# A change to a kernel

A Trainium2 kernel in raw Bass. Each change is traced through the code before it is run; then its result is given, and at the end why.

## The inputs

From the reference program:

~~~python
kernel_name = 'mk_decoder_postln_d2_seqx_r4_3dfd7f'
~~~

The reference program's inputs, by name, type and shape:

~~~text
x: float32 [4, 512, 512]
ctx_2048: float32 [4, 512, 512]
L0_attn_W_in: float32 [512, 1536]
L0_attn_b_in: float32 [1536]
L0_attn_W_out: float32 [512, 512]
L0_attn_b_out: float32 [512]
L0_attn_gamma: float32 [512]
L0_attn_beta: float32 [512]
L0_ffn_gate_w: float32 [512, 64]
L0_ffn_gate_proj_w: float32 [64, 512, 192]
L0_ffn_up_proj_w: float32 [64, 512, 192]
L0_ffn_down_proj_w: float32 [64, 192, 512]
L1_attn_w_qkv: float32 [1536, 512]
L1_attn_b_qkv: float32 [1536]
L1_attn_w_out: float32 [512, 512]
L1_attn_b_out: float32 [512]
L1_xattn_w: float32 [512]
L1_xattn_u: float32 [512]
L1_ffn_gate_weight: float32 [128, 512]
L1_ffn_gate_up_proj: float32 [48, 384, 512]
L1_ffn_down_proj: float32 [48, 512, 192]
L1_ffn_old_to_new: int32 [128]
~~~

## The kernel

This version passes the check below. Parts that the changes do not touch are left out, as marked.

~~~python
from contextlib import ExitStack
import concourse.bass as bass
from concourse import mybir
ALU = mybir.AluOpType
ACT = mybir.ActivationFunctionType
AX = mybir.AxisListType
F32 = mybir.dt.float32
F32R = mybir.dt.float32r
BF16 = mybir.dt.bfloat16
I32 = mybir.dt.int32
U32 = mybir.dt.uint32
P = 128
B, S, D = 4, 512, 512
# ... lines 14 to 16 left out
KC = D // P
# ... lines 18 to 32 left out
ROUND = 2 * NF
# ... lines 34 to 40 left out
LOADS0 = (7 + KC, 5)
# ... lines 42 to 51 left out
    def wait(self, n=None):
        self.eng.wait_ge(self.sem, self.base + (self.n if n is None else n))
def settle(eng, passed):
    eng.sem_inc(passed, 1)
def alloc(nc, ctx):
    def sb(name, shape, dt=F32):
        return ctx.enter_context(nc.sbuf_tensor(name, shape, dt))
# ... lines 59 to 73 left out
def clear_rows(sp, rows, zero, sem):
    sp.dma_start(rows.rearrange("(j p) n -> p j n", p=P),
                 zero[:, :].unsqueeze(1).to_broadcast([P, TILES + 1, D])).then_inc(sem, 16)
class Roots:
    def __init__(self, nc, asked, there, before):
        self.nc, self.asked, self.there, self.before = nc, asked, there, before
# ... lines 80 to 111 left out
def layernorm_act(nc, dst, src, rstd, shift, ready, tiles=BT):
    for j in range(tiles):
        nc.scalar.activation(dst[:, j, :], src[:, j, :], ACT.Identity, bias=shift[:, j:j + 1], scale=rstd[:, j:j + 1]).then_inc(ready, 1)
def scaled_blocks(nc, dst, src, scale, ready):
    for n in range(16):
        nc.scalar.activation(dst[:, n, :], src[:, n, :], ACT.Copy, scale=scale[:, n:n + 1]).then_inc(ready, 1)
# ... lines 118 to 131 left out
def mixer_one(nc, d, s):
    ctx = ExitStack()
    with ctx:
        sb, ps, sem = alloc(nc, ctx)
# ... lines 136 to 200 left out
        tb = ps("tb", [P, 2, 512])
# ... lines 202 to 206 left out
        s_wi, s_w = s["weights"]
        s_set = sem("constants_set")
# ... lines 209 to 248 left out
        NI, NW = LOADS0
# ... lines 250 to 253 left out
        def _(sp):
# ... lines 255 to 258 left out
            sp.sem_inc(s_x2f, 1)
            load_x(0)
            for dst, src in ((s["ident"], "ident"), (gamma, "gamma"), (beta, "beta"),
                             (bkv[0:1, 0:2 * D], "bkv"), (bkv[32:33, 0:2 * D], "bkv"), (bkv[0:1, 2 * D:], "bout0"), (bkv[32:33, 2 * D:], "bout0")):
                sp.dma_start(dst if src in ("bkv", "bout0") else dst[:], d[src]).then_inc(s_wi, 16)
            for kc in range(KC):
                sp.dma_start(w_raw[kc], d["w_in"][:, kc, :]).then_inc(s_wi, 16)
            for dst, src in ((cos, "cos"), (sin, "sin"), (bq, "bq"), (w_out, "w_out"), (gate, "gate")):
                sp.dma_start(dst[:], d[src]).then_inc(s_w, 16)
            load_ct(0)
            sp.wait_ge(s_empty, 3)
            sp.wait_ge(s_set, 6)
# ... lines 271 to 274 left out
            def step(b, a, more):
# ... lines 276 to 281 left out
                if b is not None:
# ... lines 283 to 287 left out
                    sp.sem_inc(s_x2f, 1)
# ... lines 289 to 295 left out
        def _(pool):
            pool.sem_inc(s_free, 1)
            nc.gpsimd.iota(s["iot"][:, :], [[1, COLS0 * P]], base=0, channel_multiplier=0,
                           allow_small_or_imprecise_dtypes=True).then_inc(passed, 1)
            nc.gpsimd.memset(s["ones"][:, :], 1.0).then_inc(s_set, 1)
            nc.gpsimd.iota(iotax[:, :, :], [[1, E0], [0, BT * TOPK]], base=0, channel_multiplier=0,
                           allow_small_or_imprecise_dtypes=True).then_inc(s_set, 1)
            nc.gpsimd.iota(tokf[:, :], [[P, BT]], base=-S, channel_multiplier=1,
                           allow_small_or_imprecise_dtypes=True).then_inc(s_set, 1)
# ... lines 305 to 307 left out
            nc.gpsimd.memset(zero[:, :], 0.0).then_inc(s_set, 1)
            nc.gpsimd.memset(one[:, :].bitcast(F32), 1.0).then_inc(s_set, 1)
            nc.gpsimd.memset(bkv_s[:, :].bitcast(F32), 0.0).then_inc(s_set, 1)
            nc.gpsimd.memset(s["macc0"][:, :], 0.0).then_inc(s_set, 1)
            nc.gpsimd.iota(s["tcol"][:, :], [[P, COLS0]], base=0, channel_multiplier=1,
                           allow_small_or_imprecise_dtypes=True).then_inc(s_set, 1)
            pool.wait_ge(s_set, 8)
            for name, op in (("tri", ALU.is_gt), ("trii", ALU.is_ge)):
                nc.gpsimd.affine_select(out=s[name][:, :], in_=s["ones"][:, :], pattern=[[1, P]], compare_op=op, fill=0.0,
                                        base=0, channel_multiplier=-1).then_inc(s_set, 1)
            pool.wait_ge(s_w, 16 * NW)
            def step(b, a, more):
                if b is not None and a is not None:
# ... lines 321 to 325 left out
                    pool.sem_inc(s_free, 1)
# ... lines 327 to 332 left out
        def _(act):
# ... lines 334 to 338 left out
            act.wait_ge(s_wi, 16 * NI)
            act.wait_ge(s_set, 10)
            for kc in range(KC):
                nc.scalar.copy(w_h[:, kc, :], w_raw[kc]).then_inc(s_set, 1)
            def transposed(a):
                for kc in range(KC):
# ... lines 345 to 347 left out
                    nc.scalar.activation(xnT_raw[kc % 2], tp[:, kc % 2, :], ACT.Identity, bias=beta[:, kc:kc + 1],
                                         scale=gamma[:, kc:kc + 1]).then_inc(s_xTe, 1)
# ... lines 350 to 358 left out
            def doubled(a, b):
# ... lines 360 to 362 left out
                for j in range(BT):
                    nc.scalar.activation(res[:, j, :], xb[:, j, :], ACT.Copy, scale=2.0).then_inc(s_rin, 1)
            def drained(b):
# ... lines 366 to 372 left out
                def normed_rows(j):
                    act.wait_ge(c_n3, b * N1 + j + 1)
                    nc.scalar.activation(x2[:, j, :], x1[:, j, :], ACT.Identity, bias=stats[2][3][:, j:j + 1],
                                         scale=stats[2][2][:, j:j + 1]).then_inc(s_x2, 1)
                def turned_rows(j):
                    act.wait_ge(s_x2p, b * KC + j + 1)
                    nc.scalar.copy(x2T[:, :, j * P:(j + 1) * P], tb[:, j % 2, :].rearrange("p (k m) -> p k m", m=P)).then_inc(s_x2e, 1)
# ... lines 380 to 402 left out
            def step(b, a, more):
# ... lines 404 to 418 left out
                if b is not None:
                    for k in range(KC):
                        act.wait_ge(s_xqp, b * KC + k + 1)
                        nc.scalar.copy(xqT[:, k, :], tb[:, k % 2, :]).then_inc(s_xqe, 1)
# ... lines 423 to 433 left out
                if b is not None:
                    for kc in range(KC):
                        act.wait_ge(s_x2p, b * KC + kc + 1)
                        nc.scalar.copy(x2T[:, kc, :], tb[:, kc % 2, :]).then_inc(s_x2e, 1)
# ... lines 438 to 449 left out
        def _(dve):
            dve.wait_ge(s_set, 9)
# ... lines 452 to 456 left out
            def split_bias():
                dve.wait_ge(s_wi, 16 * NI)
# ... lines 459 to 462 left out
            def split_w():
                for kc in range(KC):
                    dve.wait_ge(s_set, 10 + kc + 1)
# ... lines 466 to 550 left out
            def quantise(b):
# ... lines 552 to 562 left out
                nc.vector.tensor_tensor(scr[:, :, :], scr[:, :, :], sx[:, :].unsqueeze(2).to_broadcast([P, 16, P]), ALU.mult).then_inc(s_xq, 1)
                assert c.n == 10, c.n
            def context_added(b, j):
                dve.wait_ge(s_cp, b * BT + j + 1)
                nc.vector.tensor_tensor(x1[:, j, :], tb[:, j % 2, :], x1[:, j, :], ALU.add).then_inc(s_ca, 1)
# ... lines 568 to 572 left out
            def route_rows(c, js, logits):
# ... lines 574 to 586 left out
                dve.sem_inc(s_exin, 1)
# ... lines 588 to 597 left out
                dve.sem_inc(s_mask, 1)
# ... lines 599 to 613 left out
            def weights_taken(c, js):
# ... lines 615 to 622 left out
                dve.sem_inc(s_idx, 1)
# ... lines 624 to 647 left out
            def quantise_rows(c, j):
# ... lines 649 to 670 left out
                nc.vector.tensor_tensor(sj, sj, sc.unsqueeze(2).to_broadcast([P, KC, P]), ALU.mult).then_inc(s_xq, 1)
# ... lines 672 to 734 left out
            def step(b, a, more):
                if a is not None and b is None:
                    split_xnT(a)
                    dve.wait_ge(s_w, 16 * NW)
# ... lines 739 to 770 left out
        def _(pe):
            pe.wait_ge(s_wi, 16 * NI)
            pe.wait_ge(s_set, 9)
# ... lines 774 to 798 left out
            def context(b, j):
                if j >= 2:
                    pe.wait_ge(s_ca, b * BT + j - 1)
                for k in range(KC):
                    i = nc.tensor.matmul(tb[:, j % 2, :], xqT[:, k, j * P:(j + 1) * P],
# ... lines 804 to 816 left out
            def drained(b):
                def rows_transposed(src, bank, done, taken, j):
                    if j >= 2:
                        pe.wait_ge(taken, b * KC + j - 1)
                    for k in range(KC):
                        i = nc.tensor.transpose(bank[:, j % 2, k * P:(k + 1) * P], src(k), ident[:, :])
# ... lines 823 to 833 left out
                def normed(j):
                    pe.wait_ge(s_x2, b * BT + j + 1)
                    rows_transposed(lambda k: x2[:, j, k * P:(k + 1) * P], tb, s_x2p, s_x2e, j)
# ... lines 837 to 869 left out
            def step(b, a, more):
# ... lines 871 to 885 left out
                if b is not None:
                    transposed(lambda j, k: scr[:, j * KC + k, :], tb, s_xq, 1, s_xqp, s_xqe, b)
# ... lines 888 to 903 left out
                if a is not None:
                    pe.wait_ge(s_qa, a * KC + KC)
                    if b is None:
                        pe.wait_ge(s_w, 16 * NW)
# ... lines 908 to 911 left out
                if b is not None:
                    transposed(lambda j, k: x2[:, j, k * P:(k + 1) * P], tb, s_x2, BT, s_x2p, s_x2e, b)
# ... lines 914 to 930 left out
def experts(nc, d, s, which):
# ... lines 932 to 937 left out
    with ctx:
        sb, ps, sem = alloc(nc, ctx)
# ... lines 940 to 980 left out
        yp = ps(f"yp{which}", [P, 2, 512])
# ... lines 982 to 1004 left out
        s_y = sem("down_product")
        s_ye = sem("y_taken")
# ... lines 1007 to 1015 left out
        def steps_used(eng):
            eng.wait_ge(s_tab, 1)
# ... lines 1018 to 1023 stand in the diff
                e = sp.value_load(listed[0:1, bass.ds(r, 1)], min_val=0, max_val=ne - 1)
                sp.dma_start(wgu[:, n * KC:(n + 1) * KC, :], wgu_d[bass.ds(e * P, P), :, :]).then_inc(s_wt, 16)
# ... lines 1026 to 1032 left out
            with sp.Fori(1, -(-ne // NR)) as g:
                for n in range(NR):
                    with sp.If(g * NR + n < n_listed):
                        sp.wait_ge(s_gl, (g - 1) * NR + (n + 1))
                        settle(sp, passed)
# ... lines 1038 to 1050 stand in the diff
            pool.wait_ge(s_lot, SCAT)
            pool.wait_ge(s_cd, 3)
            for k in range(cols):
# ... lines 1054 to 1062 left out
            def scatter_add(t):
                if t >= 2:
                    pool.wait_ge(s_add[t % 2], (t // 2) * 16)
                pool.wait_ge(s_ye, t + 3)
# ... lines 1067 to 1085 left out
                pool.wait_ge(s_add[n], n_steps * (8 * G))
            for q in range(G):
                pool.wait_ge(s_g[q], n_steps * 16 + (32 if q < LEAD - G else 16))
# ... lines 1089 to 1095 stand in the diff
                nc.scalar.copy(xT_h[:, q, :], tpx[:, q, :]).then_inc(s_xTh, 1)
            def silu(t, q):
                act.wait_ge(s_gu, t + 1)
# ... lines 1099 to 1102 left out
            def weighted(g, q, peeled):
                act.wait_ge(s_y, g * G + q + 2)
                if not peeled:
                    act.wait_ge(s_add[q % 2], g * (8 * G) + (q // 2) * 16 - 16)
                nc.scalar.activation(ysb[:, q, :], yp[:, q % 2, :], ACT.Copy, scale=wts[:, bass.ds(g * G + q, 1)]).then_inc(s_ye, 1)
# ... lines 1108 to 1124 left out
        def _(dve):
            c = Count(dve, c_dve, 0)
            dve.wait_ge(s_cp, 1)
            top = float(TOK)
            c.done(nc.vector.tensor_scalar(cnt[:, :], tpx[0:ne, 0, 0:1], top, float(P - 1), ALU.min, ALU.add))
# ... lines 1130 to 1138 left out
            dve.sem_inc(s_cd, 1)
            dve.wait_ge(s_cp, 2)
            c.done(nc.vector.tensor_copy(endc[:, :], tpx[0:ne, 1, 0:2]))
            c.done(nc.vector.tensor_scalar(used[:, 1:2], gu[0:1, 0, 0:1], float(G - 1), float(G), ALU.add, ALU.max))
# ... lines 1143 to 1150 left out
            dve.sem_inc(s_cd, 1)
            dve.wait_ge(s_cp, 3)
            c.done(nc.vector.tensor_copy(listed[:, 0:ne], gu[0:1, 1, 0:ne]))
            for k in range(cols):
                c.done(nc.vector.tensor_tensor(blk[:, k, 1:2], tcol[:, k:k + 1], tph[:, k, 1:2], ALU.subtract))
                c.wait()
                c.done(nc.vector.scalar_tensor_tensor(blk[:, k, 0:1], tph[:, k, 0:1], float(reg // P), blk[:, k, 1:2], ALU.mult, ALU.add))
                c.wait()
                c.done(nc.vector.tensor_scalar(blki[:, k:k + 1], blk[:, k, 0:1], float(ne * reg // P), None, ALU.min))
                c.wait()
            dve.sem_inc(s_cd, 1)
# ... lines 1162 to 1165 left out
            for k in range(1, AHEAD + 1):
                c.wait()
                c.done(nc.vector.scalar_tensor_tensor(wordf[:, 0:cols * P - AHEAD], first[:, k:cols * P - AHEAD + k], float(RANKS // 2 << k),
# ... lines 1169 to 1176 left out
            dve.sem_inc(s_cd, 1)
# ... lines 1178 to 1182 left out
            dve.sem_inc(s_tab, 1)
# ... lines 1184 to 1230 left out
            with dve.Fori(0, steps) as g:
                with dve.If(g < n_steps):
                    r, f = ranks(dve, g * G + 3, G + 1)
                    for q in range(G):
                        split_xT(g * G + q + 3, (q + 3) % 2)
                        dve.wait_ge(s_y, g * G + q + 1)
# ... lines 1237 to 1239 left out
                        split_weights(r[q + 1], f[q + 1], 1)
                        split_hT(g * G + q + 1, (q + 1) % 2)
# ... lines 1242 to 1248 stand in the diff
            nc.tensor.matmul(tpx[0:ne, 1, 0:1], s["trii"][0:ne, 0:ne], nt[:, 0:1], start=True, stop=True)
            nc.tensor.matmul(tpx[0:ne, 1, 1:2], tri[0:ne, 0:ne], some16[:, 0:1], start=True, stop=True)
# ... lines 1251 to 1254 left out
            nc.tensor.matmul(gu[0:1, 1, ne:ne + cols * P], some16[:, 0:1], past[:, :], start=True, stop=True)
            for k in range(cols):
# ... lines 1257 to 1262 stand in the diff
                i = nc.tensor.transpose(tpx[:, 1, k * P:(k + 1) * P], lot[:, k, :, 1].bitcast(F32), ident[:, :])
            i.then_inc(s_cp, 1)
# ... lines 1265 to 1282 left out
            def down(t, q, r):
                pe.wait_ge(s_hTl, t + 1)
                pe.wait_ge(s_dl, r * 2 + 2)
                pe.wait_ge(s_ye, t + 1)
                n = r % NB
                upper, lower, rest = (w[:, bass.ds(n, 1), :].rearrange("p a n -> p (a n)") for w in (wd_h, wd_l, wd_r))
                nc.tensor.matmul(yp[:, q, :], hT_h[:, q, 0:P], upper, start=True, stop=False)
                nc.tensor.matmul(yp[:, q, :], hT_l[:, q, 0:P], upper, start=False, stop=False)
                nc.tensor.matmul(yp[:, q, :], hT_h[:, q, 0:P], lower, start=False, stop=False)
                nc.tensor.matmul(yp[:, q, :], hT_h[:, q, P:2 * P], rest, start=False, stop=False)
                nc.tensor.matmul(yp[:, q, :], hT_l[:, q, P:2 * P], rest, start=False, stop=True).then_inc(s_y, 1)
# ... lines 1294 to 1308 left out
def kept_experts(nc, d, s):
# ... lines 1310 to 1312 left out
    with ctx:
        sb, ps, sem = alloc(nc, ctx)
# ... lines 1315 to 1335 left out
        yp = ps("ypk", [P, 2, 512])
# ... lines 1337 to 1356 left out
        s_y = sem("down_product")
        s_ye = sem("y_taken")
# ... lines 1359 to 1380 left out
        def _(pool):
# ... lines 1382 to 1389 left out
            def scatter_add(t):
                if t >= 2:
                    pool.wait_ge(s_add[t % 2], (t // 2) * 16)
                pool.wait_ge(s_ye, t + 3)
# ... lines 1394 to 1409 left out
        def _(act):
            act.sem_inc(s_ye, 2)
# ... lines 1412 to 1416 left out
            def down_upper(g, n, reused):
                act.wait_ge(s_wt[n % 2], (g * (NF // 2) + n // 2) * 48 + 48)
                if reused:
                    act.wait_ge(s_y, g * ROUND + (2 * n + 3 - ROUND))
# ... lines 1421 to 1439 left out
            def weighted(g, q, reused):
                act.wait_ge(s_y, g * ROUND + q + 2)
# ... lines 1442 to 1444 left out
                nc.scalar.activation(ysb[0:m, q % G, :], yp[0:m, q % 2, :], ACT.Copy,
                                     scale=wts[0:m, bass.ds(g * ROUND + q, 1)]).then_inc(s_ye, 1)
# ... lines 1447 to 1475 left out
        def _(dve):
# ... lines 1477 to 1521 left out
            dve.sem_inc(s_tab, 1)
# ... lines 1523 to 1526 left out
            dve.sem_inc(s_tab, 1)
# ... lines 1528 to 1535 left out
        def _(pe):
            pe.sem_inc(s_y, 1)
# ... lines 1538 to 1551 left out
            def gate_up(g, n):
                pe.wait_ge(s_xTl, g * ROUND + 2 * n + 2)
                pe.wait_ge(s_gl, g * NF + n + 1)
                for c, (bank, at) in enumerate(((0, 0), (0, CAP), (1, 0))):
# ... lines 1556 to 1560 left out
            def down(g, n):
                pe.wait_ge(s_hl, g * (4 * NF) + 4 * n + 4)
                pe.wait_ge(s_dl, g * (2 * NF) + 2 * n + 2)
                for q in (2 * n, 2 * n + 1):
                    m = IR if q % 2 else P
                    at = slice(P, CAP) if q % 2 else slice(0, P)
                    out = yp[0:m, q % 2, :]
                    pe.wait_ge(s_ye, g * ROUND + q + 1)
# ... lines 1569 to 1572 left out
                    nc.tensor.matmul(out, h_l[:, n % 2, 1, at], wd_r[:, n, :], start=False, stop=True).then_inc(s_y, 1)
# ... lines 1574 to 1584 left out
def mixer_two(nc, d, s):
    ctx = ExitStack()
    with ctx:
        sb, ps, sem = alloc(nc, ctx)
        w_h = sb("wqk_wvo_h", [P, KC, 2 * D], F32R)
        w_l = sb("wqk_wvo_l", [P, KC, 2 * D], F32R)
# ... lines 1591 to 1597 stand in the diff
        o2n16 = sb("o2n16", [P, EOLD], BF16)
        iota16 = sb("iota16", [P, EOLD, BT * TOPK], BF16)
        o2nx = sb("o2nx", [P, EOLD, BT * TOPK], BF16)
# ... lines 1601 to 1619 left out
        a2, e2, aa = (s[n] for n in ("a2", "e2", "aa"))
# ... lines 1621 to 1625 left out
        x5, x5T = aa, ee
        hotold = a2[:, :, :].rearrange("p k n -> p (k n)").bitcast(BF16)[:, 0:BT * TOPK * EOLD].rearrange("p (e n) -> p e n", n=BT * TOPK)
        hot = a2[:, :, :].rearrange("p k n -> p (k n)").bitcast(BF16)[:, 0:BT * TOPK * E1].rearrange("p (e n) -> p e n", n=BT * TOPK)
        halves = [e2[:, :, :].rearrange("p k n -> p (k n)").bitcast(BF16)[:, lo:lo + BT * TOPK * w].rearrange("p (e n) -> p e n", e=w)
                  for lo, w in ((0, EOLD // 2), (BT * TOPK * EOLD // 2, EOLD // 4), (0, EOLD // 8))]
        where = e2[:, :, :].rearrange("p k n -> p (k n)")[:, 0:BT * TOPK * E1].rearrange("p (e n) -> p e n", n=BT * TOPK)
        wqT, wkT, wvT, wo = a2, e2, aa, p1[:, :, 1:S + 1]
        lg = e2[:, :, :].rearrange("p k n -> p (k n)")[:, BT * TOPK * E1:].rearrange("p (j e) -> p j e", e=EOLD)
# ... lines 1634 to 1649 left out
        tb = ps("tb3", [P, 2, 512])
        lgp = tb[:, 0, :].rearrange("p (j e) -> p j e", e=EOLD)
        posp = tp[:, 1, 0:BT * E1].rearrange("p (j e) -> p j e", e=E1)
        s_wi, s_w = s["weights"]
        s_set = sem("constants_set")
# ... lines 1655 to 1670 left out
        s_fold = sem("weights_folded")
# ... lines 1672 to 1689 left out
        s_idx = sem("slots_ready")
        s_scat = s["scattered"][1]
        s_in, s_ct, s_rin, s_op, s_st, s_x5f, s_free, s_zero = s["mixer"]
# ... lines 1693 to 1699 stand in the diff
        done2 = (B * N2, B * N2, (B - 1) * N2 + BT)
        DN3, DR3 = done2[2] + (B - 1) * N2, 2 * (B - 1) + BT
        KRT, KSL = 20, 17
        @block.sync
        def _(sp):
# ... lines 1705 to 1710 left out
            for dst, src in ((wo, "wo1"), (gate, "gate1")):
                sp.dma_start(dst[:], d[src]).then_inc(s_w, 16)
            sp.dma_start(bout[:, :], d["bout1"].to_broadcast([P, D])).then_inc(s_w, 16)
            sp.dma_start(o2ni[:, :], d["o2n"].to_broadcast([P, EOLD])).then_inc(s_w, 16)
            load_ct(0)
            sp.wait_ge(s_empty, 3)
            sp.wait_ge(s_set, 7)
# ... lines 1718 to 1721 left out
            def step(b, a, more):
# ... lines 1723 to 1728 left out
                if b is not None:
# ... lines 1730 to 1738 left out
                    sp.sem_inc(s_x5f, 1)
# ... lines 1740 to 1742 left out
        def _(pool):
# ... lines 1744 to 1747 left out
            nc.gpsimd.iota(iota16[:, :, :], [[1, EOLD], [0, BT * TOPK]], base=0, channel_multiplier=0,
                           allow_small_or_imprecise_dtypes=True).then_inc(s_set, 1)
            nc.gpsimd.iota(iotax[:, :, :], [[1, E1], [0, BT * TOPK]], base=0, channel_multiplier=0,
                           allow_small_or_imprecise_dtypes=True).then_inc(s_set, 1)
            nc.gpsimd.iota(tokf[:, :], [[P, BT]], base=-S, channel_multiplier=1,
                           allow_small_or_imprecise_dtypes=True).then_inc(s_set, 1)
# ... lines 1754 to 1756 left out
            nc.gpsimd.memset(zero[:, :], 0.0).then_inc(s_set, 1)
            nc.gpsimd.memset(s["macc1"][:, :], 0.0).then_inc(s_set, 1)
            nc.gpsimd.memset(one[:, :].bitcast(F32), 1.0).then_inc(s_set, 1)
            nc.gpsimd.memset(vb[:, :].bitcast(F32), 0.0).then_inc(s_set, 1)
            pool.wait_ge(s_set, 7)
            for n in range(1, B):
                add_odd_tiles(n)
            for b in range(B - 1):
# ... lines 1765 to 1768 left out
                if b < B - 2:
                    pool.wait_ge(s_scat, b * (16 * BT * TOPK) + 16 * BT * TOPK)
                    pool.sem_inc(s_free, 1)
            pool.wait_ge(s_zero, 128)
            for j in range(BT - 1):
# ... lines 1774 to 1776 left out
                if j == 0:
                    pool.wait_ge(s_scat, (B - 1) * (16 * BT * TOPK))
                    pool.sem_inc(s_free, 1)
        @block.scalar
        def _(act):
            act.wait_ge(s_set, 7)
            def folded(done, ic, bank, at, scale):
                act.wait_ge(s_fold, done + ic + 1)
                nc.scalar.activation(w_h[:, ic, at:at + D], bank, ACT.Copy, scale=scale).then_inc(s_set, 1)
            def biased(a, n):
                act.wait_ge(s_qp, a * KC + n + 1)
                nc.scalar.activation(qT[:, n, :], mm[:, n, :], ACT.Identity, bias=cg[:, n:n + 1]).then_inc(s_qe, 1)
            def row_terms(a):
                act.wait_ge(s_r, a + 1)
                nc.scalar.activation(rr[:, :], tp[:, 0, 0:BT], ACT.Identity, bias=cg[:, 2 * KC:2 * KC + 1]).then_inc(s_re, 1)
# ... lines 1792 to 1799 left out
            def averaged(a):
                for k in range(KC):
                    act.wait_ge(s_x4p, a * KC + k + 1)
                    nc.scalar.copy(kk[:, k, :], tb[:, k % 2, :]).then_inc(s_x4e, 1)
            def root(n, b):
                roots[n].give(act, b, stats[n][2][:, :])
            def normed(n, c_n, b, base, dst, src, ready):
                act.wait_ge(c_n, (b + 1) * N2 + done2[n])
                layernorm_act(nc, dst, src, stats[n][2], stats[n][3], ready)
            def step(b, a, more):
                if a is not None and b is None:
                    root(0, 0)
# ... lines 1812 to 1819 stand in the diff
                    kept(a)
                    for n in range(KC):
                        biased(a, n)
                    row_terms(a)
                if a is not None:
                    for j in range(BT):
                        act.wait_ge(s_mx, a * BT + j + 1)
                        nc.scalar.activation(pr[:, j, :], mm[:, j, :], ACT.Exp, bias=mx[:, j:j + 1], scale=-1.0,
                                             accum_out=sums[:, j:j + 1]).then_inc(s_pe, 1)
                if b is not None:
                    for n, t in enumerate((a2, e2, ee)):
                        act.wait_ge(s_arg, b * NARG + KC + n)
                        nc.scalar.activation(t[:, :, :], t[:, :, :], ACT.Exp).then_inc(s_exp, 1)
                if a is not None:
                    if b is None:
                        for ic in range(KC):
                            folded(KC + 1, ic, tb[:, ic % 2, :], D, 1.0)
# ... lines 1837 to 1842 left out
                if b is not None:
                    act.wait_ge(s_arg, b * NARG + NARG)
                    nc.scalar.activation(inv[:, :, :], a2[:, :, :], ACT.Ln).then_inc(s_exp, 1)
                    act.wait_ge(s_exp, b * 5 + 4)
                    nc.scalar.activation(inv[:, :, :], inv[:, :, :], ACT.Exp, scale=-1.0).then_inc(s_exp, 1)
# ... lines 1848 to 1856 left out
                if b is not None and a is None:
# ... lines 1858 to 1861 left out
                    def normed_rows(j):
                        act.wait_ge(c_n3, DN3 + j + 1)
                        nc.scalar.activation(x5[:, j, :], x4[:, j, :], ACT.Identity, bias=shift[:, j:j + 1],
                                             scale=rstd[:, j:j + 1]).then_inc(s_x5, 1)
# ... lines 1866 to 1889 left out
                if b is not None:
                    for kc in range(KC):
                        act.wait_ge(s_x5p, b * KC + kc + 1)
                        nc.scalar.copy(x5T[:, kc, :], tb[:, kc % 2, :]).then_inc(s_x5e, 1)
# ... lines 1894 to 1909 left out
        def _(dve):
            for t, val in ((o1, -1e38), (p1, 0.0), (q1, 0.0)):
                nc.vector.memset(t[:, :, 0:1], val).then_inc(s_dset, 1)
            dve.sem_inc(s_idx, 1)
            dve.wait_ge(s_set, 7)
# ... lines 1915 to 1925 left out
            def split_folded(first, bank, at, scale):
                for ic in range(KC):
                    dve.wait_ge(s_set, first + ic + 1)
                    nc.vector.scalar_tensor_tensor(w_l[:, ic, at:at + D], bank(ic), scale, w_h[:, ic, at:at + D].bitcast(F32),
                                                   ALU.mult, ALU.subtract).then_inc(s_dset, 1)
# ... lines 1931 to 1959 left out
            def scan_args(b):
                c = Count(dve, c_av, b * KAV)
                for k in range(KC):
                    dve.wait_ge(s_x4e, b * KC + k + 1)
                    c.done(nc.vector.tensor_tensor_scan(o1[:, k, 1:S + 1], dec[:, k:k + 1].to_broadcast([P, S]), kk[:, k, :],
                                                        -1e38, ALU.add, ALU.max))
                c.wait()
                for k in range(KC):
                    nc.vector.scalar_tensor_tensor(a2[:, k, :], o1[:, k, 0:S], dec[:, k:k + 1], o1[:, k, 1:S + 1],
                                                   ALU.add, ALU.subtract).then_inc(s_arg, 1)
                nc.vector.tensor_tensor(e2[:, :, :], kk[:, :, :], o1[:, :, 1:S + 1], ALU.subtract).then_inc(s_arg, 1)
                for k in range(KC):
                    c.done(nc.vector.scalar_tensor_tensor(ee[:, k, :], kk[:, k, :], bon[:, k:k + 1], o1[:, k, 0:S],
# ... lines 1973 to 1976 left out
            def scan_sums(b):
# ... lines 1978 to 1981 left out
                c.done(nc.vector.tensor_tensor(ev2, e2[:, :, :], ct[:, :, :], ALU.mult))
                for k in range(KC):
                    c.done(nc.vector.tensor_tensor_scan(q1[:, k, 1:S + 1], a2[:, k, :], e2[:, k, :], 0.0, ALU.mult, ALU.add))
                c.wait()
                for k in range(KC):
                    c.done(nc.vector.tensor_tensor_scan(p1[:, k, 1:S + 1], a2[:, k, :], ev2[:, k, :], 0.0, ALU.mult, ALU.add))
                c.wait()
                assert c.n == KSC - KAR, c.n
            def average(b, following):
                c = Count(dve, c_av, b * KAV + KSC)
                dve.wait_ge(s_exp, b * 5 + 3)
                nc.vector.tensor_tensor(a2[:, :, :], q1[:, :, 0:S], ee[:, :, :], ALU.add).then_inc(s_arg, 1)
                c.done(nc.vector.tensor_tensor(e2[:, :, :], ee[:, :, :], ct[:, :, :], ALU.mult))
                c.wait()
                c.done(nc.vector.tensor_tensor(e2[:, :, :], e2[:, :, :], p1[:, :, 0:S], ALU.add))
# ... lines 1997 to 2000 left out
                c.done(nc.vector.tensor_tensor(a2[:, :, :], a2[:, :, :], inv[:, :, :], ALU.mult))
                c.wait()
                c.done(nc.vector.scalar_tensor_tensor(inv[:, :, :], a2[:, :, :], 2.0, inv[:, :, :], ALU.subtract, ALU.mult))
                c.wait()
                c.done(nc.vector.scalar_tensor_tensor(kk[:, :, :], e2[:, :, :], -1.0, inv[:, :, :], ALU.mult, ALU.mult))
                c.wait()
                dve.sem_inc(s_yy, 1)
                assert c.n == KAV - KSC, c.n
            def norm3(b):
                c = Count(dve, c_n3, b * N2 + done2[2])
                dve.wait_ge(s_x4, b * BT + BT)
                for j in range(BT):
                    dve.wait_ge(s_yp, b * BT + j + 1)
                    nc.vector.tensor_tensor(x4[:, j, :], x4[:, j, :], tb[:, j % 2, :], ALU.add).then_inc(s_ya, 1)
# ... lines 2015 to 2017 left out
            def route_rows(c, js, logits, at):
                rows = slice(js[0] * TOPK, (js[-1] + 1) * TOPK)
                nj = len(js)
                c.done(nc.vector.tensor_tensor(lg[:, js[0]:js[-1] + 1, :], logits, gone[:, :].unsqueeze(1).to_broadcast([P, nj, EOLD]), ALU.add))
# ... lines 2022 to 2032 left out
                c.done(nc.vector.tensor_tensor(ej, vj, vj[:, :, 0:1].to_broadcast([P, nj, TOPK]), ALU.subtract))
                c.wait()
                dve.sem_inc(s_exin, 1)
# ... lines 2036 to 2039 left out
                c.done(nc.vector.tensor_tensor(old, iota16[:, :, 0:nr], e816[:, rows].unsqueeze(1).to_broadcast([P, EOLD, nr]), ALU.is_equal))
# ... lines 2041 to 2043 left out
                src = old
                with nc.allow_low_precision("one number below 128 and zeros"):
                    for t in halves:
                        w = src.shape[1] // 2
                        c.done(nc.vector.tensor_tensor(t[:, :, at:at + nr], src[:, 0:w, :], src[:, w:2 * w, :], ALU.add))
                        c.wait()
                        src = t[:, :, at:at + nr]
                c.done(nc.vector.tensor_reduce(en[:, rows], src.rearrange("p e n -> p n e"), AX.X, ALU.add))
# ... lines 2052 to 2054 left out
                c.done(nc.vector.tensor_tensor(hot[:, :, rows], iotax[:, :, rows], en16[:, rows].unsqueeze(1).to_broadcast([P, E1, nj * TOPK]),
# ... lines 2056 to 2061 left out
                dve.sem_inc(s_mask, 1)
            def slots_rows(c, js, positions, slot, pair):
                rows = slice(js[0] * TOPK, (js[-1] + 1) * TOPK)
                nj = len(js)
                c.done(nc.vector.tensor_tensor(where[:, :, rows].rearrange("p e (j k) -> p e j k", k=TOPK),
                                               hot[:, :, rows].rearrange("p e (j k) -> p e j k", k=TOPK),
                                               positions.rearrange("p j e -> p e j").unsqueeze(3).to_broadcast([P, E1, nj, TOPK]), ALU.mult))
# ... lines 2069 to 2071 left out
                c.done(nc.vector.tensor_scalar(ok[:, rows], pos8[:, rows], float(CAP), None, ALU.is_lt))
                c.wait()
                c.done(nc.vector.scalar_tensor_tensor(ok[:, rows], en[:, rows], 0.0, ok[:, rows], ALU.is_ge, ALU.mult))
                c.done(nc.vector.scalar_tensor_tensor(pos8[:, rows], en[:, rows], float(REG1), pos8[:, rows], ALU.mult, ALU.add))
# ... lines 2076 to 2082 left out
                c.done(nc.vector.tensor_copy(pair[:, rows, 0].rearrange("p (j k) -> p j k", k=TOPK),
                                             tokf[:, js[0]:js[-1] + 1].unsqueeze(2).to_broadcast([P, nj, TOPK])))
# ... lines 2085 to 2090 left out
                c.done(nc.vector.tensor_tensor(pair[:, rows, 1].bitcast(F32).rearrange("p (j k) -> p j k", k=TOPK), ej,
                                               sj.unsqueeze(2).to_broadcast([P, nj, TOPK]), ALU.mult))
                c.wait()
                dve.sem_inc(s_idx, 1)
# ... lines 2095 to 2099 left out
            def slots(b):
# ... lines 2101 to 2109 left out
                c.done(nc.vector.tensor_scalar(tokf[:, :], tokf[:, :], float(S), None, ALU.add))
# ... lines 2111 to 2115 left out
            def drained():
                c = Count(dve, c_sm, B * (BT + 1))
                stat, mv, rstd, shift = stats[2]
                c.done(nc.vector.tensor_scalar(tokf[:, :], tokf[:, :], float(S), None, ALU.add))
                dve.wait_ge(s_x4, B * BT)
                def added_asked(j):
                    dve.wait_ge(s_yp, (B - 1) * BT + j + 1)
                    nc.vector.tensor_tensor(x4[:, j, :], x4[:, j, :], tb[:, j % 2, :], ALU.add).then_inc(s_ya, 1)
# ... lines 2124 to 2166 left out
            split_folded(7, lambda ic: mm[:, ic, :], 0, -SCALE)
            split_xT(0)
            dve.wait_ge(s_w, 16 * NW)
            nc.vector.tensor_copy(o2n[:, :], o2ni[:, :]).then_inc(s_dset, 1)
            dve.wait_ge(s_dset, KC + 4)
            nc.vector.tensor_copy(o2nx[:, :, :], o2n[:, :].unsqueeze(2).to_broadcast([P, EOLD, BT * TOPK])).then_inc(s_dset, 1)
# ... lines 2173 to 2177 left out
            def step(b, a, more):
                if a is not None and b is None:
                    dve.wait_ge(s_fold, KC + 1)
                    nc.vector.tensor_tensor(bout[:, :], bout[:, :], tb[:, 1, :], ALU.add).then_inc(s_dset, 1)
# ... lines 2182 to 2185 left out
                    nc.vector.tensor_tensor(vb[32:33, :], bout[32:33, :], vb[32:33, :].bitcast(F32), ALU.subtract).then_inc(s_dset, 1)
                if a is not None:
                    score_max(a)
                if b is not None:
                    scan_args(b)
                if a is not None and b is None:
                    split_folded(8 + KC, lambda ic: tb[:, ic % 2, :], D, 1.0)
                if b is not None:
                    scan_sums(b)
                    average(b, more and a + 1)
                if a is not None and b is None and more:
                    norm1(a + 1, False)
                if a is not None:
# ... lines 2199 to 2213 left out
        def _(pe):
            pe.wait_ge(s_wi, 16 * NI)
            ident = s["ident"]
            def transposed(src, bank, ready, done, taken, b, before=0):
                pe.wait_ge(ready, b * BT + BT)
                for k in range(KC):
                    if k >= 2:
                        pe.wait_ge(taken, b * KC + (before * KC + k - 1))
                    for j in range(BT):
                        i = nc.tensor.transpose(bank[:, k % 2, j * P:(j + 1) * P], src[:, j, k * P:(k + 1) * P], ident[:, :])
# ... lines 2224 to 2245 left out
            def row_sums(a):
                for j in range(BT):
                    for kc in range(KC):
                        i = nc.tensor.matmul(tp[:, 0, j:j + 1], xTr[:, kc, j * P:(j + 1) * P], cg[:, KC + kc:KC + kc + 1],
# ... lines 2250 to 2258 left out
            def weights_folded():
                for ic in range(KC):
                    for oc in range(KC):
# ... lines 2262 to 2278 stand in the diff
                                         start=(k == 0), stop=(k == KC - 1))
                i.then_inc(s_fold, 1)
            def output_folded():
                pe.wait_ge(s_set, 8 + KC)
                pe.wait_ge(s_dset, KC + 8)
                for ic in range(KC):
                    if ic >= 2:
                        pe.wait_ge(s_dset, KC + 11 + ic - 1)
                    for oc in range(KC):
                        i = nc.tensor.matmul(tb[:, ic % 2, :], wvT[:, oc, ic * P:(ic + 1) * P], wo[:, oc, :],
                                             start=(oc == 0), stop=(oc == KC - 1))
                    i.then_inc(s_fold, 1)
# ... lines 2291 to 2316 left out
            def step(b, a, more):
# ... lines 2318 to 2343 left out
                if b is not None:
                    pe.wait_ge(s_yy, b + 1)
                    for j in range(BT):
                        if j >= 2:
                            pe.wait_ge(s_ya, b * BT + j - 1)
                        for k in range(KC):
                            i = nc.tensor.transpose(tb[:, j % 2, k * P:(k + 1) * P], kk[:, k, j * P:(j + 1) * P], ident[:, :])
# ... lines 2351 to 2357 left out
                if b is not None:
                    transposed(x5, tb, s_x5, s_x5p, s_x5e, b)
# ... lines 2360 to 2370 left out
                transposed(x4, tb, s_x4, s_x4p, s_x4e, a)
# ... lines 2372 to 2384 left out
def finish(nc, d, s):
    ctx = ExitStack()
    with ctx:
        sb, ps, sem = alloc(nc, ctx)
# ... lines 2389 to 2393 left out
        mv = sb("mv5", [P, NG, GT, 2])
        rstd = sb("rstd5", [P, NG, GT])
        shift = sb("shift5", [P, NG, GT])
# ... lines 2397 to 2403 stand in the diff
        roots = Roots(nc, s["asked"][0], s["there"][0], 2 * B)
        block = ctx.enter_context(nc.Block(no_gpsimd_drain=True))
        BASE, FIRST, LATER = B * 20, 3 * GT, 2
# ... lines 2407 to 2409 left out
        def _(sp):
            for n in range(NG):
                for t, dst in ((d["acc1"], xb), (d["odd1"], xbo)):
                    sp.dma_start(dst[:, n, :, :], rows(t, n)).then_inc(loaded[n][0], 16)
# ... lines 2414 to 2450 left out
def program(nc, d):
    ctx = ExitStack()
    with ctx:
        sb, ps, sem = alloc(nc, ctx)
        s = dict(passed=sem("waits_passed"), odd=sem("odd_rows_joined"), joined=sem("first_odd_rows_joined"),
# ... lines 2456 to 2459 left out
                 split=sem("xT_split"), weights=[sem("first_weights_loaded"), sem("weights_loaded")], asked=[sem(f"root_asked{n}") for n in range(3)],
# ... lines 2461 to 2467 left out
                 iot=sb("iot", [E0, COLS0 * P], BF16), tcol=sb("tcol", [P, COLS0]),
                 macc0=sb("macc0", [P, E0], BF16), macc1=sb("macc1", [P, E1], BF16))
        mixer_one(nc, d, s)
# ... lines 2471 to 2477 stand in the diff
        finish(nc, d, s)
def layouts(x, ctx_2048, L0_attn_W_in, L0_attn_b_in, L0_attn_W_out, L0_attn_b_out, L0_attn_gamma, L0_attn_beta,
            L0_ffn_gate_w, L0_ffn_gate_proj_w, L0_ffn_up_proj_w, L0_ffn_down_proj_w, L1_attn_w_qkv, L1_attn_b_qkv,
# ... lines 2481 to 2494 left out
    arrays = dict(
# ... lines 2496 to 2503 left out
        wqkv=L1_attn_w_qkv.reshape(3 * KC, P, D).transpose(1, 0, 2), wo1=chunked(L1_attn_w_out.T), gate1=chunked(L1_ffn_gate_weight.T),
        bqkv=column(L1_attn_b_qkv), bout1=L1_attn_b_out[None, :], decay=column(L1_xattn_w), bonus=column(L1_xattn_u),
# ... lines 2506 to 2527 left out
~~~

## The check

Each version is built for the chip and then run in the instruction-level simulator with its race detector on. The run must end, and the outputs must be finite and agree with the reference within bounds. A version can fail by a data race, a semaphore race, a deadlock, NaN or inf, wrong values, a read of memory that it has not written, or a refusal by the build. The simulator fills memory that was never written with NaN and refuses most reads of bytes that still belong to an earlier tile. The race detector takes semaphore waits and drains, with what follows from them, as order. Queue order serves between TensorE's matmuls and transposes, except in the row-tile case below; on another engine it does not order a compute instruction's write after an earlier compute instruction's read, whatever the distance. It also counts as data races, when nothing orders them, two engines on one PSUM bank and 32-partition quadrant, reads included; two matmuls from different row tiles of one tiling mode into one bank and quadrant; and two Pool instructions in which different Q7 cores both read or both write the same 16 partitions, the cores being counted from each operand's start partition. A wait on an engine's compute instruction covers its earlier compute instructions. Most reads of SBUF or PSUM bytes last written under another tensor's name are refused, padding included.

## Change 1, to the kernel above

~~~diff
--- before.py
+++ after.py
@@ -1018,6 +1018,10 @@
             return eng.value_load(used[0:1, 0:1], min_val=1, max_val=steps)
         @block.sync
         def _(sp):
+            s_wi, s_w = s["weights"]
+            sp.dma_start(s["bqkv"][:, :], d["bqkv"]).then_inc(s_wi, 16)
+            for n, dst in enumerate((s["a2"], s["e2"])):
+                sp.dma_start(dst[:, :, :], d["wqkv"][:, n * KC:(n + 1) * KC, :]).then_inc(s_wi, 16)
             sp.wait_ge(s_cd, 3)
             n_listed = sp.value_load(used[0:1, 2:3], min_val=1, max_val=ne)
             def load(r, n):
@@ -1038,13 +1042,9 @@
                         sp.wait_ge(s_dl, (g - 1) * (NR * 2) + (n * 2 + 2))
                         settle(sp, passed)
                         load(g * NR + n, n)
-            s_wi, s_w = s["weights"]
-            sp.dma_start(s["bqkv"][:, :], d["bqkv"]).then_inc(s_wi, 16)
-            for n, dst in enumerate((s["a2"], s["e2"])):
-                sp.dma_start(dst[:, :, :], d["wqkv"][:, n * KC:(n + 1) * KC, :]).then_inc(s_wi, 16)
             sp.dma_start(s["aa"][:, :, :], d["wqkv"][:, 2 * KC:3 * KC, :]).then_inc(s_w, 16)
-            for dst, src in (("dec", "decay"), ("bon", "bonus")):
-                sp.dma_start(s[dst][:], d[src]).then_inc(s_w, 16)
+            sp.dma_start(s["dec"][:, :], d["decay"]).then_inc(s_wi, 16)
+            sp.dma_start(s["bon"][:, :], d["bonus"]).then_inc(s_w, 16)
         @block.gpsimd
         def _(pool):
             scatter(nc, tab, s, ne * reg - 1, s_lot, BT - 1)
@@ -1089,7 +1089,8 @@
             settle(pool, passed)
         @block.scalar
         def _(act):
-            act.sem_inc(s_ye, 2)
+            act.wait_ge(s_y, 1)
+            nc.scalar.activation(s["cg"][:, :], yp[:, 0, 0:2 * KC + 1], ACT.Copy, scale=-float(D) ** -0.5).then_inc(s_ye, 2)
             n_steps = steps_used(act)
             def copy_xT(t, q):
                 act.wait_ge(s_xT, t + 1)
@@ -1242,7 +1243,6 @@
                         split_weights(r[q + 1], f[q + 1], 2)
         @block.tensor
         def _(pe):
-            pe.sem_inc(s_y, 1)
             ident, ones, tri = s["ident"], s["ones"], s["tri"]
             nc.tensor.matmul(tpx[0:ne, 0, 0:1], macc[:, :], ones[:, 0:1], start=True, stop=True).then_inc(s_cp, 1)
             pe.wait_ge(s_cd, 1)
@@ -1257,6 +1257,20 @@
                 nc.tensor.matmul(tph[:, k, 0:1], past[:, k * P:(k + 1) * P], ones[0:ne, 0:1], start=True, stop=True)
                 i = nc.tensor.matmul(tph[:, k, 1:2], past[:, k * P:(k + 1) * P], nt[:, 0:1], start=True, stop=True)
             i.then_inc(s_cp, 1)
+            wqT, wkT, bqkv = s["a2"], s["e2"], s["bqkv"]
+            pe.wait_ge(s["weights"][0], 16 * (LOADS0[0] + 3))
+            for ic in range(KC):
+                for oc in range(KC):
+                    nc.tensor.matmul(yp[:, 0, ic:ic + 1], wkT[:, oc, ic * P:(ic + 1) * P], bqkv[:, oc:oc + 1],
+                                     start=(oc == 0), stop=(oc == KC - 1))
+            for ic in range(KC):
+                for oc in range(KC):
+                    nc.tensor.matmul(yp[:, 0, KC + ic:KC + ic + 1], wqT[:, oc, ic * P:(ic + 1) * P], bqkv[:, KC + oc:KC + oc + 1],
+                                     start=(oc == 0), stop=(oc == KC - 1))
+            for oc in range(KC):
+                i = nc.tensor.matmul(yp[:, 0, 2 * KC:2 * KC + 1], bqkv[:, oc:oc + 1].to_broadcast([P, P]), bqkv[:, KC + oc:KC + oc + 1],
+                                     start=(oc == 0), stop=(oc == KC - 1))
+            i.then_inc(s_y, 1)
             pe.wait_ge(s_cd, 4)
             for k in range(cols):
                 nc.tensor.transpose(tpx[:, 0, k * P:(k + 1) * P], lotf[:, k, :], ident[:, :])
@@ -1591,7 +1605,7 @@
         pr = sb("pr3", [P, BT, D])
         one = sb("one3", [P, P], F32R)
         vb = sb("vb", [P, D], F32R)
-        cg = sb("cg", [P, 2 * KC + 1])
+        cg = s["cg"]
         rr = sb("rr", [P, BT])
         gate = sb("gate1", [P, KC, EOLD])
         bqkv, dec, bon = (s[n] for n in ("bqkv", "dec", "bon"))
@@ -1693,7 +1707,7 @@
         passed = s["passed"]
         roots = [Roots(nc, s["asked"][n], s["there"][n], B if n < 2 else B - 1 + BT) for n in range(3)]
         block = ctx.enter_context(nc.Block(no_gpsimd_drain=True))
-        NI, NW = (m + n for m, n in zip(LOADS0, (3, 7)))
+        NI, NW = (m + n for m, n in zip(LOADS0, (4, 6)))
         SCALE = float(D) ** -0.5
         NARG = KC + 3
         N1, N2 = 9, 10
@@ -1812,8 +1826,7 @@
                     normed(0, c_n1, 0, B, x3, x3, s_x3)
                     for ic in range(KC):
                         folded(0, ic, mm[:, ic, :], 0, -SCALE)
-                    act.wait_ge(s_fold, KC + 1)
-                    nc.scalar.activation(cg[:, :], tb[:, 0, 0:2 * KC + 1], ACT.Copy, scale=-SCALE).then_inc(s_set, 1)
+                    act.sem_inc(s_set, 1)
                     act.wait_ge(s_set, 8 + KC)
                     transposed(a)
                     act.wait_ge(s_x3, BT)
@@ -2262,17 +2275,6 @@
                         i = nc.tensor.matmul(mm[:, ic, :], wqT[:, oc, ic * P:(ic + 1) * P], wkT[:, oc, :],
                                              start=(oc == 0), stop=(oc == KC - 1))
                     i.then_inc(s_fold, 1)
-                for ic in range(KC):
-                    for oc in range(KC):
-                        nc.tensor.matmul(tb[:, 0, ic:ic + 1], wkT[:, oc, ic * P:(ic + 1) * P], bqkv[:, oc:oc + 1],
-                                         start=(oc == 0), stop=(oc == KC - 1))
-                for ic in range(KC):
-                    for oc in range(KC):
-                        nc.tensor.matmul(tb[:, 0, KC + ic:KC + ic + 1], wqT[:, oc, ic * P:(ic + 1) * P], bqkv[:, KC + oc:KC + oc + 1],
-                                         start=(oc == 0), stop=(oc == KC - 1))
-                for oc in range(KC):
-                    nc.tensor.matmul(tb[:, 0, 2 * KC:2 * KC + 1], bqkv[:, oc:oc + 1].to_broadcast([P, P]), bqkv[:, KC + oc:KC + oc + 1],
-                                     start=(oc == 0), stop=(oc == KC - 1))
                 pe.wait_ge(s_w, 16 * NW)
                 for k in range(KC):
                     i = nc.tensor.matmul(tb[:, 1, :], bqkv[:, 2 * KC + k:2 * KC + k + 1].to_broadcast([P, P]), wo[:, k, :],
@@ -2397,7 +2399,7 @@
         c_dve = s["norm_steps"][0]
         s_o = s["norm_steps"][2]
         s_st = s["mixer"][4]
-        NI, NW = (m + n for m, n in zip(LOADS0, (3, 7)))
+        NI, NW = (m + n for m, n in zip(LOADS0, (4, 6)))
         loaded = [(s["mixer"][0], 2 * B * 16 + 16), (s["mixer"][1], 2 * B * 16), (s["weights"][0], NI * 16), (s["weights"][1], NW * 16),
                   (s["mixer"][7], 128), (s["router"][0], 2 * ROUTED), (s["router"][1], 2 * ROUTED), (s["router"][4], 2 * ROUTED)]
         passed = s["passed"]
@@ -2471,7 +2473,7 @@
         with ExitStack() as held:
             sb, _, _ = alloc(nc, held)
             s.update(a2=sb("a2", [P, KC, S]), e2=sb("e2", [P, KC, S]), aa=sb("aa", [P, KC, S]),
-                     bqkv=sb("bqkv", [P, 3 * KC]), dec=sb("dec", [P, KC]), bon=sb("bon", [P, KC]))
+                     bqkv=sb("bqkv", [P, 3 * KC]), cg=sb("cg", [P, 2 * KC + 1]), dec=sb("dec", [P, KC]), bon=sb("bon", [P, KC]))
             experts(nc, d, s, 0)
             mixer_two(nc, d, s)
         kept_experts(nc, d, s)
~~~

### Trace

1. Hunks in order.
   - experts sync, start: the bqkv, a2 and e2 loads (s_wi) move ahead of `sp.wait_ge(s_cd, 3)`.
   - experts sync, end: those three leave; dec moves from s_w to s_wi; aa and bon stay on s_w.
   - experts scalar: `act.sem_inc(s_ye, 2)` becomes a wait on s_y >= 1 and an activation yp bank 0 -> cg with `.then_inc(s_ye, 2)`.
   - experts tensor: `pe.sem_inc(s_y, 1)` leaves; matmuls into yp[:, 0, 0:9] come in, and the last increments s_y.
   - mixer_two: cg becomes `s["cg"]`; NI, NW become LOADS0 + (4, 6).
   - mixer_two scalar: the s_fold wait and the cg activation with `.then_inc(s_set, 1)` become `act.sem_inc(s_set, 1)`.
   - mixer_two tensor: the cg matmuls into tb bank 0 leave.
   - finish: NI, NW again. program: cg is allocated beside bqkv.

2. Load counts. LOADS0 = (11, 5), since KC = 4. On s_wi, the experts issue bqkv, a2, e2 and dec: 4, so NI = 15 and the wait is 240. On s_w: aa and bon, then wo1, gate1, bout1 and o2n: 6, so NW = 11 and the wait is 176. Both match, and finish uses the same bases.

3. Can the new PE wait, 16 * 14 = 224, be met by dec instead of one of its three loads? dec is issued only after the Fori over weight rounds. For each listed round after the first NR, that loop waits on s_gl and s_dl. DVE makes those splits only after its wait for s_cp >= 4, and PE gives that fourth increment after the 224 wait in its stream. If n_listed were at most NR, the loop would not hold dec back. n_listed depends on the inputs and NR is not printed, so this stays a lesser doubt.

4. Early writes to a2, e2 and bqkv. They lie in memory that mixer_one has left. Whether a store from mixer_one can still be reading there depends on its final waits and on the block end, which are left out. No fault can be stated from the printed lines.

5. yp bank 0. Groups run one at a time: column 0 gets oc = 0..3 with start at 0 and stop at 3, then column 1, up to column 8. Each start clears the bank's written-bits, not its data, as the Trainium skill's PSUM page states. A finished column is not accumulated into again, so its value stays. Operands are the same tensors and shapes as in the removed block. The 9 fp32 columns are all written before cg reads them.

6. Handover of yp. Act waits on s_y >= 1, given by the last matmul; matmuls complete in order, so all nine columns are there. `down(0, ...)` waits on s_ye >= 1, which only the cg activation can give, so bank 0 is overwritten after that read. t = 1 needs 2, present; t = 2 needs 3, from the first weighted row. `weighted` at g = 0, q = 0 waits on s_y >= 2, as before. DVE's s_y >= 1 is now met by the fold. No cycle shows: the PE fold needs only s_wi, whose loads have no wait before them, and the printed Act stream has no duty before its s_tab wait.

7. Is `.then_inc(s_ye, 2)` legal on an activation? Every other printed compute increment is 1, and the skill's overview says compute semaphores step by 1. `then_inc` does take the amount as an argument, and the earlier sequencer form also used 2. A refusal is possible but not shown.

8. dec's reader. DVE waits on s_w, which no longer covers dec. But PE waits s_wi >= 240, then gives s_fold, Act's `folded` follows it, and DVE's split waits on that s_set. dec is read later, in scan_args. The chain covers it if every link is a true completion, which leads to s_set.

9. s_set in mixer_two. Pool brings it to 7. Act then runs `folded(0, ic, ...)` for ic = 0..3; each waits on s_fold >= ic + 1 and issues an activation into w_h[:, ic, 0:512] with `.then_inc(s_set, 1)`: 8, 9, 10, 11 on completion. Before the change the twelfth increment was attached to the cg activation, queued behind those four and completing after them. Now it is `act.sem_inc(s_set, 1)`, with no wait between it and the activation for ic = 3.

10. Does `sem_inc` wait for that activation? The Trainium skill's PSUM page says semaphore operations are sequencer-only instructions, that the sequencer waits only for prior instructions to be dispatched, and that a trailing increment is no completion signal. The printed code agrees: `dve.sem_inc(s_cd, 1)`, `dve.sem_inc(s_exin, 1)` and `dve.sem_inc(s_yy, 1)` follow a c.wait(). So the bare increment can land while ic = 3 is in flight.

11. Who waits at intermediate values? DVE's `split_folded(7, ...)` runs `dve.wait_ge(s_set, first + ic + 1)`: 8, 9, 10, 11. At ic = 3 it wants 11. Values on hand: 7, plus three completed activations, plus the bare increment = 11. The wait passes while the fourth activation is still writing w_h[:, 3, 0:512], and DVE then reads `w_h[:, ic, at:at + D]`. The wait for 11 can thus be met by either of two increments that nothing orders. If more activations are still in flight, the waits at lower values are ambiguous too.

12. Could another line close it? The removed `act.wait_ge(s_fold, KC + 1)` concerned PE's progress, not Act's completions, and it is gone. `act.wait_ge(s_set, 8 + KC)` comes after the bare increment; its value 12 needs all five, so it orders what follows on Act, not DVE's wait for 11. DVE reads mm and w_h with no further wait. PE's `pe.wait_ge(s_set, 8 + KC)` also needs all five and is sound. So the suspicion stands only for DVE's split.

13. Removed block in mixer_two tensor. s_fold still gets KC from the mm folds and one from the tb bank 1 group, so KC + 1 is right for DVE's bout step. tb bank 0 has no cg reader left; `output_folded` still waits on s_set 12. cg's later readers, `biased` and `row_terms` on Act and `row_sums` on PE, read s["cg"], written under the same name by Act in the experts; PE reaches it behind the s_ye waits there.

14. Space: cg moves 36 bytes per partition into the held group, too little to decide anything by itself.

15. Weighing. The experts part holds up on the printed lines: its riskiest access, the cg read of yp bank 0, is closed by `pe.wait_ge(s_ye, t + 1)`. The fault is the unordered `act.sem_inc(s_set, 1)`, which can satisfy DVE's wait for 11 in place of the last fold's increment. The expected report is a semaphore race; the read of w_h would be the data race behind it. Lesser risks are a refusal of the increment by 2 and dec against the 224 wait.

Verdict before the run: it fails with a semaphore race (chance of passing: 17 in 100).

### Result

The version failed with a semaphore race.

~~~text
SemaphoreRace: DVE (I-8512) waits for semaphore $202 constants_set >= 8, which can be met by Activation (I-8075) (incremented it to 8) and also by Activation (I-8082) (incremented it to 12): on hardware the wait may pass after either.
~~~

## Trying a fix

Steps 9 to 12 found this. Activation I-8082 is the bare `act.sem_inc(s_set, 1)`, making 12; I-8075 is the first fold's increment to 8. DVE I-8512 is `split_folded` at `ic` = 0. The bare increment has to follow all four fold completions, so Activation must wait for 11.

~~~diff
--- before.py
+++ after.py
@@ -1827,4 +1827,5 @@
                     for ic in range(KC):
                         folded(0, ic, mm[:, ic, :], 0, -SCALE)
+                    act.wait_ge(s_set, 7 + KC)
                     act.sem_inc(s_set, 1)
                     act.wait_ge(s_set, 8 + KC)
~~~

The new wait for 11 counts Pool's seven increments and all four folds, so the bare twelfth comes after every increment that DVE's waits for 8 to 11 count. Totals stay the same, and the folds do not depend on the twelfth, so no cycle arises. The main risk is a fault hidden so far: the order of dec before `scan_args`, the shared weight-load counts, or left-out bookkeeping in a later block. Chance of passing: 84 in 100.

The patched version passed the check.

The run confirms the placement: a wait for 11 before the bare increment clears the message, though the patched version was not run on a chip. It cures the fault and keeps the whole change. It holds Activation back no further than its next line, whose wait for 12 already needed all four folds. The pass does not prove that dec stays clear of PE's wait for 224 with a shorter list of experts.

## Why change 1 failed

The rule that decides the case comes from the PSUM skill page: a sequencer-only increment can fire once earlier instructions are dispatched, whereas an increment attached to an engine instruction fires on its completion. A later increment that could stand in for one that the wait counts is safe for that wait only if it is ordered after that wait or after the increments counted by it. Before the change, the cg activation carried the fifth increment and completed after the four folds of its queue.

A chip could be harmed: DVE's wait for 11 may pass while the fourth fold is still writing `w_h`, giving a wrong `w_l`. Not run on a chip.

The trace in hindsight. Steps 9 to 11 decided it, and they hold. Step 11 worked the value 11 and only mentioned the lower values; the message reports the lowest of DVE's four waits. Recounted: 15 loads make 240, 11 make 176, 14 make 224, and 7 + 3 + 1 = 11.

Step 7's doubt is settled for the checker, since the patched version keeps `.then_inc(s_ye, 2)`. Steps 3 and 8 doubted dec, against the wait for 224 and before its reader; the patched version leaves dec on s_wi and passed, for the inputs of the check. Step 4 rested on left-out lines; the patched version keeps those early loads too.

To carry over. When an engine instruction that carried an increment is removed and a bare `sem_inc` keeps the count, check every wait on that semaphore at a lower value: unless it is ordered after that wait or after the increments that the wait counts, the bare increment can land before earlier instructions complete and stand in for theirs.
